# Reordered ScalarE work in the step loop (score exponentials, transposed-score copies, evacuations) and regrouped the VectorE expert weight sum

A Trainium2 kernel in raw Bass, reviewed for correctness before it was run.

## The reference

~~~python
import numpy as np
import jax
import jax.numpy as jnp
def _softmax(x, axis=-1):
    return jax.nn.softmax(x, axis=axis)
def _gelu(x):
    return jax.nn.gelu(x, approximate=True)
def _silu(x):
    return jax.nn.silu(x)
def _sigmoid(x):
    return jax.nn.sigmoid(x)
def _layernorm(x, axis=-1, eps=1e-05):
    m = jnp.mean(x, axis=axis, keepdims=True)
    v = jnp.var(x, axis=axis, keepdims=True)
    return (x - m) / jnp.sqrt(v + eps)
def _scatter_add(tgt, idx, src, axis=0):
    return tgt.at[idx].add(src)
def _segment_sum(src, seg, n):
    return jax.ops.segment_sum(src, seg, n)
kernel_name = 'mk_adaln_d1_jaxref_r8_1d2f2d'
def setup_inputs(seed: int=0):
    np.random.seed(seed)
    _w = jnp.asarray
    def _L0_attn_setup():
        import jax, jax.numpy as jnp
        import numpy as np
        DIM = 128
        HEADS = 16
        DIM_HEAD = 64
        DIM_INNER = HEADS * DIM_HEAD
        SCALE = DIM_HEAD ** (-0.5)
        def rmsnorm(x, w):
            eps = jnp.asarray(jnp.finfo(x.dtype).eps, x.dtype)
            var = jnp.mean(jnp.square(x), axis=-1, keepdims=True)
            return x * jax.lax.rsqrt(var + eps) * w
        key = jax.random.key(seed)
        ks = jax.random.split(key, 6)
        tokens = jax.random.normal(ks[0], (2, 256, DIM), dtype=jnp.float32)
        norm_w = jnp.ones((DIM,), dtype=jnp.float32)
        Wq = jax.random.normal(ks[1], (DIM, DIM_INNER), dtype=jnp.float32) * 0.02
        Wkv = jax.random.normal(ks[2], (DIM, 2 * DIM_INNER), dtype=jnp.float32) * 0.02
        Wout = jax.random.normal(ks[3], (DIM_INNER, DIM), dtype=jnp.float32) * 0.02
        Wg = jax.random.normal(ks[4], (DIM, HEADS), dtype=jnp.float32) * 0.02
        return {'tokens': tokens, 'norm_w': norm_w, 'Wq': Wq, 'Wkv': Wkv, 'Wout': Wout, 'Wg': Wg}
    _L0_attn_in = _L0_attn_setup()
    def _L0_ffn_setup():
        import jax, jax.numpy as jnp
        import numpy as np
        B, T, D = (2, 256, 128)
        DCD = 512
        RET = 128
        NEXP = 512
        NKEYS = 64
        H = 4
        KPH = 8
        key = jax.random.key(seed)
        ks = jax.random.split(key, 10)
        s = lambda k, shape, scale: jax.random.normal(k, shape, jnp.float32) * scale
        return {'hidden_states': jax.random.normal(ks[0], (B, T, D), jnp.float32), 'Wg': s(ks[1], (D, DCD), 0.02), 'bg': jnp.zeros((DCD,), jnp.float32), 'Wu': s(ks[2], (D, DCD), 0.02), 'bu': jnp.zeros((DCD,), jnp.float32), 'Wd': s(ks[3], (DCD, D), 0.02), 'bd': jnp.zeros((D,), jnp.float32), 'Wq': s(ks[4], (D, RET * H), 0.02), 'keys': s(ks[5], (H, NKEYS, 2, RET // 2), 0.02), 'down_embed': s(ks[6], (NEXP, D), 0.02), 'up_embed': s(ks[7], (NEXP, D), 0.02)}
    _L0_ffn_in = _L0_ffn_setup()
    _L0_c = _w((lambda *s: np.random.randn(*s).astype(np.float32) * 0.05)(32, 128))
    _L0_wmod = _w((lambda *s: np.random.randn(*s).astype(np.float32) * 0.05)(128, 6 * 128) * 128 ** (-0.5))
    _d = {'L0_attn_tokens': _L0_attn_in['tokens'], 'L0_attn_norm_w': _L0_attn_in['norm_w'], 'L0_attn_Wq': _L0_attn_in['Wq'], 'L0_attn_Wkv': _L0_attn_in['Wkv'], 'L0_attn_Wout': _L0_attn_in['Wout'], 'L0_attn_Wg': _L0_attn_in['Wg'], 'L0_ffn_Wg': _L0_ffn_in['Wg'], 'L0_ffn_bg': _L0_ffn_in['bg'], 'L0_ffn_Wu': _L0_ffn_in['Wu'], 'L0_ffn_bu': _L0_ffn_in['bu'], 'L0_ffn_Wd': _L0_ffn_in['Wd'], 'L0_ffn_bd': _L0_ffn_in['bd'], 'L0_ffn_Wq': _L0_ffn_in['Wq'], 'L0_ffn_keys': _L0_ffn_in['keys'], 'L0_ffn_down_embed': _L0_ffn_in['down_embed'], 'L0_ffn_up_embed': _L0_ffn_in['up_embed'], 'L0_c': _L0_c, 'L0_wmod': _L0_wmod}
    _x0 = _d['L0_attn_tokens']
    _d['L0_attn_tokens'] = jax.random.normal(jax.random.fold_in(jax.random.key(seed), 1), (32, 256, 128), dtype=_x0.dtype)
    del _x0
    return _d
def reference(L0_attn_tokens, L0_attn_norm_w, L0_attn_Wq, L0_attn_Wkv, L0_attn_Wout, L0_attn_Wg, L0_ffn_Wg, L0_ffn_bg, L0_ffn_Wu, L0_ffn_bu, L0_ffn_Wd, L0_ffn_bd, L0_ffn_Wq, L0_ffn_keys, L0_ffn_down_embed, L0_ffn_up_embed, L0_c, L0_wmod):
    def _L0_attn_ref(tokens, norm_w, Wq, Wkv, Wout, Wg):
        import jax, jax.numpy as jnp
        import numpy as np
        DIM = 128
        HEADS = 16
        DIM_HEAD = 64
        DIM_INNER = HEADS * DIM_HEAD
        SCALE = DIM_HEAD ** (-0.5)
        def rmsnorm(x, w):
            eps = jnp.asarray(jnp.finfo(x.dtype).eps, x.dtype)
            var = jnp.mean(jnp.square(x), axis=-1, keepdims=True)
            return x * jax.lax.rsqrt(var + eps) * w
        b, n, _ = tokens.shape
        x = rmsnorm(tokens, norm_w)
        q = x @ Wq
        kv = x @ Wkv
        k, v = jnp.split(kv, 2, axis=-1)
        def split_heads(t):
            return t.reshape(b, n, HEADS, DIM_HEAD).transpose(0, 2, 1, 3)
        q, k, v = map(split_heads, (q, k, v))
        sim = jnp.einsum('bhid,bhjd->bhij', q, k) * SCALE
        causal_mask = jnp.triu(jnp.ones((n, n), dtype=bool), k=1)
        sim = jnp.where(causal_mask, jnp.asarray(-jnp.finfo(sim.dtype).max, sim.dtype), sim)
        attn = jax.nn.softmax(sim, axis=-1)
        out = jnp.einsum('bhij,bhjd->bhid', attn, v)
        gates = jax.nn.sigmoid(x @ Wg)
        gates = gates.transpose(0, 2, 1)[..., None]
        out = gates * out
        out = out.transpose(0, 2, 1, 3).reshape(b, n, DIM_INNER)
        return out @ Wout
    def _L0_ffn_ref(hidden_states, Wg, bg, Wu, bu, Wd, bd, Wq, keys, down_embed, up_embed):
        import jax, jax.numpy as jnp
        import numpy as np
        B, T, D = (2, 256, 128)
        DCD = 512
        RET = 128
        NEXP = 512
        NKEYS = 64
        H = 4
        KPH = 8
        b, t, d = hidden_states.shape
        q = (hidden_states @ Wq).reshape(b, t, 2, H, RET // 2)
        sim = jnp.einsum('btphn,hkpn->pbthk', q, keys)
        sc, ix = jax.lax.top_k(sim, KPH)
        sx, sy = (sc[0], sc[1])
        ixx, ixy = (ix[0], ix[1])
        all_sc = (sx[..., :, None] + sy[..., None, :]).reshape(b, t, H, KPH * KPH)
        all_ix = (ixx[..., :, None] * NKEYS + ixy[..., None, :]).reshape(b, t, H, KPH * KPH)
        scores, pk = jax.lax.top_k(all_sc, KPH)
        idx = jnp.take_along_axis(all_ix, pk, axis=-1)
        de = down_embed[idx]
        ue = up_embed[idx]
        w = jnp.einsum('btd,bthkd->bthk', hidden_states, de)
        w = jax.nn.silu(w) * jax.nn.softmax(scores, axis=-1)
        experts_states = jnp.einsum('bthk,bthkd->btd', w, ue)
        mlp = jax.nn.silu(hidden_states @ Wg + bg) * (hidden_states @ Wu + bu) @ Wd + bd
        return mlp + experts_states
    x = L0_attn_tokens
    mod = (_silu(L0_c) @ L0_wmod).reshape(L0_c.shape[0], 6, 1, -1)
    sa, ca, ga, sb, cb, gb = (mod[:, 0], mod[:, 1], mod[:, 2], mod[:, 3], mod[:, 4], mod[:, 5])
    ga = (2 * (ga >= 0) - 1) * jnp.maximum(jnp.abs(ga), 0.25)
    gb = (2 * (gb >= 0) - 1) * jnp.maximum(jnp.abs(gb), 0.25)
    h = _layernorm(x, axis=-1) * (1 + ca) + sa
    x = x + ga * _L0_attn_ref(h, L0_attn_norm_w, L0_attn_Wq, L0_attn_Wkv, L0_attn_Wout, L0_attn_Wg)
    h = _layernorm(x, axis=-1) * (1 + cb) + sb
    x = x + gb * _L0_ffn_ref(h, L0_ffn_Wg, L0_ffn_bg, L0_ffn_Wu, L0_ffn_bu, L0_ffn_Wd, L0_ffn_bd, L0_ffn_Wq, L0_ffn_keys, L0_ffn_down_embed, L0_ffn_up_embed)
    return x
_drawn_inputs = setup_inputs
def setup_inputs(seed=0):
    import zlib
    import numpy as np
    out = dict(_drawn_inputs(seed))
    spreads = {'L0_attn_norm_w': (1.0, 0.6),
     'L0_ffn_bg': (0.0, 0.8),
     'L0_ffn_bu': (0.0, 0.8),
     'L0_ffn_bd': (0.0, 0.998)}
    factors = {'L0_attn_Wq': 8.0,
     'L0_attn_Wkv': 8.0,
     'L0_attn_Wout': 8.0,
     'L0_attn_Wg': 8.0,
     'L0_ffn_Wg': 8.0,
     'L0_ffn_Wu': 8.0,
     'L0_ffn_Wd': 8.0,
     'L0_ffn_Wq': 56.703,
     'L0_ffn_keys': 54.911,
     'L0_ffn_down_embed': 8.0,
     'L0_ffn_up_embed': 8.0}
    for name, (base, spread) in spreads.items():
        noise = np.random.default_rng([zlib.crc32(name.encode()), seed]).standard_normal(out[name].shape)
        drawn = base * np.exp(spread * noise) if base else spread * noise
        out[name] = jnp.asarray(drawn.astype(out[name].dtype))
    for name, factor in factors.items():
        out[name] = (out[name] * factor).astype(out[name].dtype)
    return out
~~~

## The kernel before

This version passed the check below.

Parts that the change does not touch are left out, as marked.

~~~python
import concourse.bass as bass
from concourse import mybir
from contextlib import ExitStack
F32 = mybir.dt.float32
BF16 = mybir.dt.bfloat16
ALU = mybir.AluOpType
ACT = mybir.ActivationFunctionType
AX_X = mybir.AxisListType.X
B, N, D = 32, 256, 128
P = 128
TB = N // P
H, DH = 16, 64
NP = H // 2
DI = H * DH
BLOCKS = TB * (TB + 1) // 2
SW = BLOCKS * P
F = 512
FC = F // P
NE = 512
EC = NE // P
RH, NK, KD, TK = 4, 64, 64, 8
NX = NE // NK
SCALE = float(DH) ** -0.5
LN_EPS = 1e-5
RMS_EPS = 2.0 ** -23
MASKED = -1e30
NSTEP = NP + 3
NW = 4
BANK = 512
ET_BLOCK = (1, 0)
AHEAD = {"a": 0, "f": -1, "x": 1}
GU_STEPS = (4, 5, 6, 7)
NMOD = 7
SA, CA, SB, CB, GA, GB, GD = range(NMOD)
def program(nc, x, norm_w, Wq, Wkv, Wout, Wgate, fWg, fbg, fWu, fbu, fWd, fbd, fWq, keys,
            down, up, cond, wmod, out):
    ctx = ExitStack()
    with ctx:
        def sb(name, shape, dt=F32):
            return ctx.enter_context(nc.sbuf_tensor(name, shape, dt))
        def sem(name):
            return ctx.enter_context(nc.semaphore(name))
# ... lines 43 to 48 left out
        nw = sb("nw", [P, 1])
        w_out = sb("w_out", [P, NP, D])
        w_g = sb("w_g", [P, F])
        w_u = sb("w_u", [P, F])
# ... lines 53 to 74 left out
        mods_dram = nc.dram_tensor("mods_dram", [B, NMOD * D], F32, kind="Internal").ap()
# ... lines 76 to 92 left out
        v = sb("v", [P, TB, H, DH + 1])
        p_sb = sb("p_sb", [P, 2, 2, SW])
        nmx = sb("nmx", [P, 2, 2, TB])
        pT = sb("pT", [P, 2, 2, SW])
        g_th = sb("g_th", [P, TB, H])
        rden = sb("rden", [P, 2, TB])
        coef = sb("coef", [P, 2, TB])
        ao = sb("ao", [P, 2, TB, P])
        aoT = sb("aoT", [P, NP, N])
        ga_o = sb("ga_o", [P, TB, D])
        x2 = sb("x2", [P, TB, D])
# ... lines 104 to 133 left out
        eo = sb("eo", [P, TB, NE])
        eT = sb("eT", [P, TB, EC, P])
        y_g = sb("y_g", [P, TB, D])
        yo = sb("yo", [P, TB, D])
        pS = ctx.enter_context(nc.psum_tensor("pS", [P, 2, 2, BANK], F32))
        pW = [ctx.enter_context(nc.psum_tensor(f"pW{n}", [P, BANK], F32)) for n in range(NW)]
# ... lines 140 to 158 left out
        xr_ready = ev("xr_ready", 1)
        s_full, s_taken, max_ready = ev("s_full", NP), ev("s_taken", NP), ev("max_ready", NP)
        t_full, pT_ready = ev("t_full", NP), ev("pT_ready", NP)
        x2_ready, x2g_ready = ev("x2_ready", 1), ev("x2g_ready", 1)
        rstd2_in, rstd2_out = ev("rstd2_in", 1), ev("rstd2_out", 1)
# ... lines 164 to 174 left out
        def jobs_of(step):
            js = []
            if step < 0:
                js += [("QK", 0, "a"), ("QK", 1, "a")]
                js += [("op", k, "f") for k in range(TB)]
                return js + [("V", n, "a") for n in range(TB)]
            early = {1: [("hT", 0)], 2: [("D", 0)], 3: [("D", 1)], 10: [("ET", 0), ("ET", 1)]}
            js += [(n, k, "f") for n, k in early.get(step, [])]
            if step in GU_STEPS:
                js.append(("GU", GU_STEPS.index(step), "f"))
            if step == 0:
                js += [("V", n, "a") for n in range(TB, 2 * TB)]
            if step + 2 < NP:
                js.append(("QK", step + 2, "a"))
            if step == 0:
                js.append(("gate", 0, "a"))
            if 2 <= step < NP + 2:
                js.append(("PV", step - 2, "a"))
            if 3 <= step:
                js.append(("AO", step - 3, "a"))
            if step == NSTEP - 2:
                js += [("xT", 0, "x"), ("y", 0, "f")]
            if step == 1:
                js += [("sim", k, "f") for k in range(TB)]
            return js
        order = [j for step in range(-1, NSTEP) for j in jobs_of(step)]
        assert len(order) % NW == 0, len(order)
        bank_of, place, count = {}, {}, {}
# ... lines 203 to 210 left out
        class Work:
            def __init__(self, eng, i, attn, ffn):
                self.eng, self.i, self.attn, self.ffn = eng, i, attn, ffn
                self.runs = {"a": attn, "f": ffn, "x": attn and not (isinstance(i, int) and i + 1 >= B)}
            def key(self, name, k):
                return bank_of[name, k], kind_of[name, k]
# ... lines 217 to 220 left out
            def before(self, name, k):
# ... lines 222 to 224 left out
                if n:
                    return now[n - 1][:2], self.batch(*now[n - 1][:2])
                if not self.ffn:
                    return None
                last = isinstance(self.i, int) and self.i == B
# ... lines 230 to 254 left out
        def _(sp):
# ... lines 256 to 273 left out
            load_next(0)
            def body(i, attn, ffn, first):
                if attn:
                    if ffn:
                        sp.wait_ge(S(x2_ready), at(x2_ready, i - 1, 1))
                        sp.wait_ge(S(h2_ready), at(h2_ready, i - 1, 1))
# ... lines 280 to 282 left out
                    if not (isinstance(i, int) and i + 1 >= B):
                        sp.wait_ge(S(xr_ready), at(xr_ready, i, 1))
                        load_next(i + 1)
                if ffn:
                    sp.wait_ge(S(yo_ready), at(yo_ready, i - 1, 1))
                    sp.dma_start(out[bass.ds(i - 1, 1)].rearrange("o (k p) d -> p (o k) d", p=P), yo[:, :, :]).then_inc(S(out_stored), 16)
# ... lines 289 to 294 left out
        def _(pool):
# ... lines 296 to 320 left out
            rstd1(0)
            def body(i, attn, ffn, first):
                f = i - 1
                if ffn:
                    pool.wait_ge(S(rstd2_in), at(rstd2_in, f, 1))
                    apart()
# ... lines 327 to 333 left out
                if attn and not (isinstance(i, int) and i + 1 >= B):
                    rstd1(i + 1)
                if ffn:
                    pool.wait_ge(S(xs_ready), at(xs_ready, f, 1))
                    for k in range(TB):
                        for h in range(RH):
                            ins = nc.gpsimd.tensor_tensor(
                                fsum[:, k, h], xs[:, k, h, :].unsqueeze(2).broadcast_to([P, NX, NK]),
                                ys[:, k, h, :].unsqueeze(1).broadcast_to([P, NX, NK]), ALU.add)
                        ins.then_inc(S(f_ready), 1)
                    pool.wait_ge(S(fexp_ready), at(fexp_ready, f, 1))
                    pool.wait_ge(S(masks_ready), at(masks_ready, f, 1))
                    nc.gpsimd.tensor_tensor(fexp[:, 0], fexp[:, 0], chosen[:, :, :], ALU.mult).then_inc(S(pool_sum), 1)
                    pool.wait_ge(S(pool_sum), at(pool_sum, f, 1))
                    nc.gpsimd.tensor_tensor(ws2[:, :, :], fexp[:, 0, 0:2, :], fexp[:, 0, 2:4, :], ALU.add).then_inc(S(pool_sum), 1)
                    pool.wait_ge(S(pool_sum), at(pool_sum, f, 2))
                    nc.gpsimd.tensor_tensor(wsum[:, 0, :], ws2[:, 0, :], ws2[:, 1, :], ALU.add).then_inc(S(pool_sum), 1)
                    pool.wait_ge(S(wsum_ready), at(wsum_ready, f, 1))
                    e = work_free[bank_of["D", 1], "f"]
                    pool.wait_ge(S(e), at(e, f, place["D", 1] + 1))
                    nc.gpsimd.tensor_tensor(eo[:, 1, :], d_s[:, 1, :], wsum[:, 1, :], ALU.mult).then_inc(S(eo_ready), 1)
                    pool.wait_ge(S(tot_ready), at(tot_ready, f, 1))
                    apart()
                    nc.gpsimd.tensor_scalar(tot[:, 0:1], tot[:, 0:1], -1.0, float(RH), ALU.mult, ALU.add).then_inc(S(pool_sum), 1)
                    pool.wait_ge(S(pool_sum), at(pool_sum, f, 4))
                    nc.gpsimd.tensor_tensor(wsum[:, 0, NE - 1:NE], wsum[:, 0, NE - 1:NE], tot[:, 0:1], ALU.add).then_inc(S(pool_sum), 1)
                    pool.wait_ge(S(pool_sum), at(pool_sum, f, 5))
                    nc.gpsimd.tensor_tensor(eo[:, 0, :], d_s[:, 0, :], wsum[:, 0, :], ALU.mult).then_inc(S(eo_ready), 1)
            run(pool, body)
        @block.scalar
        def _(act):
            act.dma_start(c_sb[:, :], cond).then_inc(load_c, 16)
            act.dma_start(wmod_sb[:, :], wmod).then_inc(load_c, 16)
            act.dma_start(bd_sb[:, :], fbd.rearrange("(o d) -> o d", o=1).broadcast_to([B, D])).then_inc(load_c, 16)
            for a in range(2):
                act.dma_start(fwq_sb[:, :, a, :], fWq[:, a * RH * KD:(a + 1) * RH * KD].rearrange("d (h n) -> d h n", h=RH)).then_inc(load_c, 16)
            act.dma_start(key_sb[:, :, :], keys.rearrange("h k p n -> k h (p n)")).then_inc(load_c, 16)
            act.dma_start(down_sb[:, :, :], down.rearrange("(c p) d -> p c d", p=P)).then_inc(load_c, 16)
            act.wait_ge(load_c, 112)
            nc.scalar.activation(c_th[:, :], c_sb[:, :], ACT.Tanh, scale=0.5).then_inc(su_act, 1)
            def expert_exp(b, k, half):
                if half == 0:
                    act.wait_ge(S(f_ready), at(f_ready, b, k + 1))
                hs = slice(half * RH // 2, (half + 1) * RH // 2)
                ins = nc.scalar.activation(fexp[:, k, hs].rearrange("p h e -> p (h e)"),
                                           fsum[:, k, hs].rearrange("p h i j -> p (h i j)"), ACT.Exp)
                if half == 1:
                    ins.then_inc(S(fexp_ready), 1)
            def body(i, attn, ffn, first):
                w = Work(act, i, attn, ffn)
                w.first_loop = first
                f = i - 1
                def evacuate(dst, src, name, k=0):
                    w.wait_full(name, k)
                    w.release(nc.scalar.copy(dst, src), name, k)
                if attn:
                    for p in range(2):
                        evacuate(qk[:, p, :], w.bank("QK", p)[:, :], "QK", p)
                def values(n):
                    k, half = divmod(n, 2)
                    evacuate(v[:, k, half * 8:half * 8 + 8, 0:DH],
                             w.bank("V", n)[:, :].rearrange("p (h d) -> p h d", h=8), "V", n)
                if attn:
                    for n in range(TB):
                        values(n)
                for s in range(NSTEP):
                    if ffn and s == 1:
                        evacuate(h2T[:, :], w.bank("hT")[:, 0:N], "hT")
                    if ffn:
                        if s == 4:
                            act.wait_ge(S(top_ready), at(top_ready, f, 1))
                            nc.scalar.activation(e8[:, :, :, :], top8[:, :, :, :], ACT.Exp).then_inc(S(e8_ready), 1)
                        if s in (2, 3):
                            k = s - 2
                            w.wait_full("D", k)
                            nc.scalar.activation(d_t[:, k, :], w.bank("D", k)[:, :], ACT.Tanh, scale=0.5).then_inc(S(d_act), 1)
                        if s in GU_STEPS:
                            c = GU_STEPS.index(s)
                            w.wait_full("GU", c)
                            bank = w.bank("GU", c)
                            nc.scalar.activation(g_t[:, c, :], bank[:, 0:N], ACT.Tanh, bias=b_gh[:, c:c + 1], scale=0.5)
                            nc.scalar.activation(u_sb[:, c, :], bank[:, N:2 * N], ACT.Identity,
                                                 bias=b_u[:, c:c + 1]).then_inc(S(gu_act), 1)
                    if attn and 1 <= s < NP + 1:
                        p = s - 1
                        act.wait_ge(S(t_full), at(t_full, i, p + 1))
                        if p >= 2:
                            w.wait_full("PV", p - 2)
                        nc.scalar.copy(pT[:, p % 2], pS[:, p % 2, :, 0:SW]).then_inc(S(pT_ready), 1)
                    if attn and s < NP:
                        act.wait_ge(S(max_ready), at(max_ready, i, s + 1))
                        for h in range(2):
                            nc.scalar.activation(p_sb[:, s % 2, h, 0:P], pS[:, s % 2, h, 0:P], ACT.Exp, bias=nmx[:, s % 2, h, 0:1])
                            ins = nc.scalar.activation(p_sb[:, s % 2, h, P:SW], pS[:, s % 2, h, P:SW], ACT.Exp, bias=nmx[:, s % 2, h, 1:2])
                        ins.then_inc(S(s_taken), 1)
                    if ffn and s == NSTEP - 1:
                        for n in range(TB):
                            evacuate(eT[:, ET_BLOCK[n]].rearrange("p c t -> p (c t)"), w.bank("ET", n)[:, :], "ET", n)
                    if ffn and s in (4, 5):
                        expert_exp(f, s - 4, 1)
                    if attn and s == 0:
                        for n in range(TB, 2 * TB):
                            values(n)
                    if attn and s + 2 < NP:
                        if s + 2 >= 4:
                            act.wait_ge(S(s_full), at(s_full, i, s - 1))
                        evacuate(qk[:, (s + 2) % 4, :], w.bank("QK", s + 2)[:, :], "QK", s + 2)
                    if attn and s == 0:
                        w.wait_full("gate")
                        w.release(nc.scalar.activation(g_th[:, :, :].rearrange("p k h -> p (k h)"), w.bank("gate")[:, 0:TB * H],
                                                       ACT.Tanh, scale=0.5), "gate")
                    if attn and 3 <= s:
                        evacuate(aoT[:, s - 3, :], w.bank("AO", s - 3)[:, 0:N], "AO", s - 3)
                    if w.runs["x"] and s == NSTEP - 2:
                        evacuate(xT[:, :], w.bank("xT")[:, 0:N], "xT")
                    if ffn and s == 1:
                        for k in range(TB):
                            evacuate(sim[:, k].rearrange("p a h n -> p (a h n)"), w.bank("sim", k)[:, :], "sim", k)
                    if ffn:
                        if s in (3, 4):
                            expert_exp(f, s - 3, 0)
                        if s == 6:
                            act.wait_ge(S(pool_sum), at(pool_sum, f, 3))
                            nc.scalar.activation(junk[:, :], wsum[:, 0, :], ACT.Copy, accum_out=tot[:, 0:1]).then_inc(S(tot_ready), 1)
            act.wait_ge(su_pe, 2)
            nc.scalar.copy(fwqT[:, :], pS[:, 0, 0, :]).then_inc(su_act, 1)
            act.wait_ge(su_pe, 3)
            nc.scalar.copy(keyT[:, :], pS[:, 0, 1, 0:RH * NK]).then_inc(su_act, 1)
            act.wait_ge(su_pe, 4)
            nc.scalar.copy(w_down[:, :], pW[2][:, :]).then_inc(su_act, 1)
            act.wait_ge(su_pe, 5)
            nc.scalar.copy(w_sim[:, 0:RH * NK], pS[:, 1, 0, 0:RH * NK])
            nc.scalar.copy(w_sim[:, RH * NK:2 * RH * NK], pS[:, 1, 1, 0:RH * NK]).then_inc(su_act, 1)
            w = Work(act, -1, True, False)
            w.wait_full("xT")
            w.release(nc.scalar.copy(xT[:, :], w.bank("xT")[:, 0:N]), "xT")
            run(act, body)
        @block.vector
        def _(dve):
            n_links = {ln1_chain: 0, attn_chain: 0, ffn_chain: 0}
            def link(ins, chain, b):
                n_links[chain] += 1
                ins.then_inc(S(chain), 1)
                dve.wait_ge(S(chain), at(chain, b, n_links[chain]))
            def apart():
                dve.nop(nofuse=True)
            def done(chain):
                assert n_links[chain] == per[chain][1], (chain, n_links[chain])
                n_links[chain] = 0
            su = [0]
# ... lines 484 to 547 left out
            def body(i, attn, ffn, first):
                w = Work(dve, i, attn, ffn)
                w.first_loop = first
                f = i - 1
                ahead = attn and not (isinstance(i, int) and i + 1 >= B)
                if ffn:
                    dve.wait_ge(S(res_loaded), at(res_loaded, f, 16))
                    dve.wait_ge(S(modB_loaded), at(modB_loaded, f, 16))
# ... lines 556 to 571 left out
                for s in range(NSTEP):
                    if attn and s < NP:
                        dve.wait_ge(S(s_full), at(s_full, i, s + 1))
                        nc.vector.reduce_max(nmx[:, s % 2, :, 0], pS[:, s % 2, :, 0:P], AX_X, negate=True)
                        nc.vector.reduce_max(nmx[:, s % 2, :, 1], pS[:, s % 2, :, P:SW], AX_X, negate=True).then_inc(S(max_ready), 1)
                    if attn and 2 <= s < NP + 2:
                        p = s - 2
                        if p == 0:
                            e = work_free[w.key("gate", 0)]
                            dve.wait_ge(S(e), at(e, i, place["gate", 0] + 1))
                        w.wait_full("PV", p)
                        pv = w.bank("PV", p)[:, 0:2 * TB * (DH + 1)].rearrange("p (h k e) -> p h k e", h=2, k=TB)
                        link(nc.vector.reciprocal(rden[:, :, :], pv[:, :, :, DH]), attn_chain, i)
                        link(nc.vector.scalar_tensor_tensor(out=coef[:, :, :], in0=g_th[:, :, 2 * p:2 * p + 2].rearrange("p k h -> p h k"),
# ... lines 586 to 589 left out
                        ins = nc.vector.tensor_tensor(ao[:, p % 2].rearrange("p k (h d) -> p h k d", h=2), pv[:, :, :, 0:DH],
                                                      coef[:, :, :].unsqueeze(3).broadcast_to([P, 2, TB, DH]), ALU.mult)
                        w.release(ins, "PV", p)
                    if ffn:
                        if s == 0:
# ... lines 595 to 604 left out
                                                                 op0=ALU.add, op1=ALU.mult)
                            w.release(ins, "D", k)
                        if s in GU_STEPS:
                            c = GU_STEPS.index(s)
                            dve.wait_ge(S(gu_act), at(gu_act, f, c + 1))
                            w.release(nc.vector.scalar_tensor_tensor(out=gu[:, c, :], in0=w.bank("GU", c)[:, 0:N], scalar=b_g[:, c:c + 1],
                                                                     in1=u_sb[:, c, :], op0=ALU.add, op1=ALU.mult), "GU", c)
                        if s == 2:
                            for k in range(TB):
                                e = work_free[w.key("sim", k)]
                                dve.wait_ge(S(e), at(e, f, place["sim", k] + 1))
                                apart()
                                for a in range(2):
                                    for h in range(RH):
                                        ins = nc.vector.max(tops[:, a, k, h, :], sim[:, k, a, h, :])
                            link(ins, ffn_chain, f)
                            nc.vector.tensor_tensor(xs[:, :, :, :], sim[:, :, 0, :, 0:NX], tops[:, 0, :, :, 0:1].broadcast_to([P, TB, RH, NX]),
                                                    ALU.subtract)
                            nc.vector.tensor_tensor(ys[:, :, :, :], sim[:, :, 1, :, :], tops[:, 1, :, :, 0:1].broadcast_to([P, TB, RH, NK]),
                                                    ALU.subtract).then_inc(S(xs_ready), 1)
                        if s == 3:
                            link(nc.vector.tensor_tensor(sxy[:, :, :, :, :].rearrange("p a k h t -> p (a k h) t"),
                                                         tops[:, :, :, :, :].rearrange("p a k h t -> p (a k h) t"),
                                                         tops[:, :, :, :, 0:1].rearrange("p a k h t -> p (a k h) t").broadcast_to([P, 2 * TB * RH, TK]),
                                                         ALU.subtract), ffn_chain, f)
                            link(nc.vector.tensor_tensor(
                                cand[:, :, :, :, :].rearrange("p k h a b -> p (k h) a b"),
                                sxy[:, 0].rearrange("p k h a -> p (k h) a").unsqueeze(3).broadcast_to([P, TB * RH, TK, TK]),
                                sxy[:, 1].rearrange("p k h a -> p (k h) a").unsqueeze(2).broadcast_to([P, TB * RH, TK, TK]),
                                ALU.add), ffn_chain, f)
                            apart()
                            for kk in range(TB):
                                for h in range(RH):
                                    ins = nc.vector.max(top8[:, kk, h, :], cand[:, kk, h].rearrange("p a b -> p (a b)"))
                            ins.then_inc(S(top_ready), 1)
                        if s == 4:
                            dve.wait_ge(S(e8_ready), at(e8_ready, f, 1))
                            link(nc.vector.reduce_sum(zz[:, :, :], e8[:, :, :, :], AX_X), ffn_chain, f)
                            link(nc.vector.reciprocal(rz[:, :, :], zz[:, :, :]), ffn_chain, f)
                            dve.wait_ge(S(f_ready), at(f_ready, f, 1))
                            for h in range(RH):
                                ins = nc.vector.tensor_scalar(chosen[:, h, :], fsum[:, 0, h].rearrange("p i j -> p (i j)"),
                                                              top8[:, 0, h, TK - 1:TK], rz[:, 0, h:h + 1], ALU.is_ge, ALU.mult)
                            ins.then_inc(S(masks_ready), 1)
                        if s in (5, 6):
                            if s == 5:
                                dve.wait_ge(S(fexp_ready), at(fexp_ready, f, 2))
                            for h in (0, 1) if s == 5 else (2, 3):
                                ins = nc.vector.scalar_tensor_tensor(
                                    out=fexp[:, 1, h, :], in0=fsum[:, 1, h].rearrange("p i j -> p (i j)"), scalar=top8[:, 1, h, TK - 1:TK],
                                    in1=fexp[:, 1, h, :], op0=ALU.is_ge, op1=ALU.mult)
                            link(ins, ffn_chain, f)
                        if s in (6, 7):
                            for h in (0, 1) if s == 6 else (2, 3):
                                ws1 = wsum[:, 1, :]
                                if h == 0:
                                    ins = nc.vector.tensor_scalar(ws1, fexp[:, 1, h, :], rz[:, 1, h:h + 1], None, ALU.mult)
                                else:
                                    ins = nc.vector.scalar_tensor_tensor(out=ws1, in0=fexp[:, 1, h, :], scalar=rz[:, 1, h:h + 1],
                                                                         in1=ws1, op0=ALU.mult, op1=ALU.add,
                                                                         accum_out=tot[:, 1:2] if h == RH - 1 else None)
                                link(ins, ffn_chain, f)
                        if s == 7:
                            link(nc.vector.tensor_scalar(tot[:, 1:2], tot[:, 1:2], -1.0, float(RH), ALU.mult, ALU.add), ffn_chain, f)
                            nc.vector.tensor_tensor(wsum[:, 1, NE - 1:NE], wsum[:, 1, NE - 1:NE], tot[:, 1:2],
                                                    ALU.add).then_inc(S(wsum_ready), 1)
                        if s == 8:
                            e = work_free[w.key("GU", FC - 1)]
                            dve.wait_ge(S(e), at(e, f, place["GU", FC - 1] + 1))
                            nc.vector.scalar_tensor_tensor(out=m_sb[:, :, :].rearrange("p c t -> p (c t)"), in0=g_t[:, :, :].rearrange("p c t -> p (c t)"),
                                                           scalar=1.0, in1=gu[:, :, :].rearrange("p c t -> p (c t)"),
                                                           op0=ALU.add, op1=ALU.mult).then_inc(S(gu_ready), 1)
                    if ahead:
                        if s == 0:
                            ln1_stats(i + 1)
                        if s == 1:
                            ln1_modulate(i + 1)
                        if s == 7:
                            ln1_rms(i + 1)
                if ffn:
                    w.wait_full("y")
                    dve.wait_ge(S(modC_loaded), at(modC_loaded, f, 16))
                    ins = nc.vector.tensor_tensor(y_g[:, :, :], w.bank("y")[:, 0:N].rearrange("p (k d) -> p k d", k=TB),
                                                  modC[:, 0:1, :].broadcast_to([P, TB, D]), ALU.mult)
                    w.release(ins, "y")
                    e = work_free[w.key("y", 0)]
                    dve.wait_ge(S(e), at(e, f, place["y", 0] + 1))
                    dve.wait_ge(S(x2g_ready), at(x2g_ready, f, 1))
                    if not first:
                        dve.wait_ge(S(out_stored), at(out_stored, f, 0))
                    nc.vector.tensor_tensor(yo[:, :, :], y_g[:, :, :], x2g[:, :, :], ALU.add).then_inc(S(yo_ready), 1)
                    done(ffn_chain)
                if attn:
                    done(attn_chain)
            run(dve, body)
        @block.tensor
        def _(pe):
            mm, tp = nc.tensor.matmul, nc.tensor.transpose
            pe.wait_ge(const_pool, 2)
            pe.wait_ge(su_dve, 2)
            tp(pW[0][:, 0:B], c_silu[:, :], ident[0:B, 0:B]).then_inc(su_pe, 1)
            pe.wait_ge(load_c, 112)
            for h in range(RH):
                ins = tp(pS[:, 0, 0, h * D:(h + 1) * D], fwq_sb[:, h].rearrange("d p n -> d (p n)"), ident[:, :])
            ins.then_inc(su_pe, 1)
            for h in range(RH):
                ins = tp(pS[:, 0, 1, h * NK:(h + 1) * NK], key_sb[:, h, :], ident[0:NK, 0:NK])
            ins.then_inc(su_pe, 1)
            for c in range(EC):
                ins = tp(pW[2][:, c * P:(c + 1) * P], down_sb[:, c, :], ident[:, :])
            ins.then_inc(su_pe, 1)
            pe.wait_ge(su_act, 3)
            for a in range(2):
                rows = slice(a * KD, (a + 1) * KD)
                for h in range(RH):
                    ins = mm(pS[:, 1, a, h * NK:(h + 1) * NK], fwqT[rows, h * D:(h + 1) * D], keyT[rows, h * NK:(h + 1) * NK],
                             start=True, stop=True)
            ins.then_inc(su_pe, 1)
# ... lines 723 to 728 left out
            def transpose_rows(w, name, rows):
                for k in range(TB):
                    ins = tp(w.bank(name)[:, k * P:(k + 1) * P], rows[:, k, :], ident[:, :])
                w.filled(ins, name)
            def body(i, attn, ffn, first):
                w = Work(pe, i, attn, ffn)
                w.first_loop = first
                f = i - 1
# ... lines 737 to 749 left out
                def scores(p):
                    released("QK", p)
                    if p >= 2 or not (isinstance(i, int) and i == 0):
                        pe.wait_ge(S(pT_ready), at(pT_ready, i, p - 1))
                    ps = pS[:, p % 2]
                    for h in range(2):
                        r = slice(h * DH, (h + 1) * DH)
                        mm(ps[:, h, 0:P], qk[r, p % 4, 0:P], qk[r, p % 4, N:N + P], start=True, stop=False, skip_group_check=True)
                    for h in range(2):
                        r = slice(h * DH, (h + 1) * DH)
                        mm(ps[:, h, P:SW], qk[r, p % 4, P:N], qk[r, p % 4, N:2 * N], start=False, stop=False, skip_group_check=True)
                    for h in range(2):
                        mm(ps[:, h, 0:P], ident_bf[:, :], mask[:, :], start=False, stop=True, skip_group_check=True)
                        ins = mm(ps[:, h, 2 * P:SW], ident_bf[:, :], mask[:, :], start=False, stop=True, skip_group_check=True)
                    ins.then_inc(S(s_full), 1)
                def transpose_scores(p):
                    pe.wait_ge(S(s_taken), at(s_taken, i, p + 1))
                    for h in range(2):
                        for b in range(BLOCKS):
                            ins = tp(pS[:, p % 2, h, b * P:(b + 1) * P], p_sb[:, p % 2, h, b * P:(b + 1) * P], ident[:, :])
                    ins.then_inc(S(t_full), 1)
                def weigh_values(p):
                    if p == 0:
                        released("V", 2 * TB - 1)
                    pe.wait_ge(S(pT_ready), at(pT_ready, i, p + 1))
                    w.wait_free("PV", p)
                    bank = w.bank("PV", p)
                    E1 = DH + 1
                    for h in range(2):
                        hh = 2 * p + h
                        o0, o1 = (2 * h) * E1, (2 * h + 1) * E1
                        mm(bank[:, o0:o0 + E1], pT[:, p % 2, h, 0:P], v[:, 0, hh, :], start=True, stop=True)
                        mm(bank[:, o1:o1 + E1], pT[:, p % 2, h, P:2 * P], v[:, 0, hh, :], start=True, stop=False)
                        ins = mm(bank[:, o1:o1 + E1], pT[:, p % 2, h, 2 * P:3 * P], v[:, 1, hh, :], start=False, stop=True)
                    w.filled(ins, "PV", p)
                def project_gate():
                    w.wait_free("gate")
# ... lines 787 to 789 left out
                def transpose_out(p):
                    released("PV", p)
                    w.wait_free("AO", p)
                    for k in range(TB):
# ... lines 794 to 800 left out
                def second_half(step):
# ... lines 802 to 809 left out
                    if step in GU_STEPS:
# ... lines 811 to 814 left out
                        w.filled(mm(bank[:, N:2 * N], w_u[:, c * P:(c + 1) * P], h2T[:, :], start=True, stop=True), "GU", c)
                    if step == NSTEP - 1:
                        for n in range(TB):
                            transpose_experts(n)
                def transpose_experts(n):
                    pe.wait_ge(S(eo_ready), at(eo_ready, f, n + 1))
                    w.wait_free("ET", n)
                    for c in range(EC):
                        ins = tp(w.bank("ET", n)[:, c * P:(c + 1) * P], eo[:, ET_BLOCK[n], c * P:(c + 1) * P], ident[:, :])
                    w.filled(ins, "ET", n)
                def project_mlp():
                    pe.wait_ge(S(gu_ready), at(gu_ready, f, 1))
# ... lines 827 to 831 left out
                def project_experts():
                    for k in ET_BLOCK:
                        released("ET", ET_BLOCK.index(k))
                        for c in range(EC):
                            ins = mm(w.bank("y")[:, k * D:(k + 1) * D], eT[:, k, c, :], w_up[:, c, :],
                                     start=False, stop=c == EC - 1, skip_group_check=True)
                    w.filled(ins, "y")
                if attn:
# ... lines 840 to 842 left out
                    project_qk(1)
                if ffn:
                    e = work_free[bank_of["AO", NP - 1], "a"]
                    pe.wait_ge(S(e), at(e, f, place["AO", NP - 1] + 1))
                    for k in range(TB):
                        w.wait_free("op", k)
                        for p in range(NP):
                            ins = mm(w.bank("op", k)[:, 0:D], aoT[:, p, k * P:(k + 1) * P], w_out[:, p, :],
                                     start=p == 0, stop=p == NP - 1)
                        w.filled(ins, "op", k)
                if attn:
                    for n in range(TB):
                        project_v(n)
                for s in range(NSTEP):
                    if attn and s < NP:
                        scores(s)
                    if ffn:
                        second_half(s)
                    if attn and 1 <= s < NP + 1:
                        transpose_scores(s - 1)
                    if attn and s == 0:
                        for n in range(TB, 2 * TB):
                            project_v(n)
                    if attn and s + 2 < NP:
                        project_qk(s + 2)
                    if attn and s == 0:
                        project_gate()
                    if attn and 2 <= s < NP + 2:
                        weigh_values(s - 2)
                    if attn and 3 <= s:
                        transpose_out(s - 3)
                    if s == NSTEP - 2:
                        transpose_x()
                    if ffn and s == NSTEP - 2:
                        project_mlp()
                    if ffn and s == NSTEP - 1:
                        project_experts()
                    if ffn and s == 1:
                        released("hT")
                        for k in range(TB):
# ... lines 883 to 888 left out
_INS = ['L0_attn_tokens', 'L0_attn_norm_w', 'L0_attn_Wq', 'L0_attn_Wkv', 'L0_attn_Wout', 'L0_attn_Wg', 'L0_ffn_Wg',
        'L0_ffn_bg', 'L0_ffn_Wu', 'L0_ffn_bu', 'L0_ffn_Wd', 'L0_ffn_bd', 'L0_ffn_Wq', 'L0_ffn_keys', 'L0_ffn_down_embed',
        'L0_ffn_up_embed', 'L0_c', 'L0_wmod']
def kernel(**inputs):
# ... lines 893 to 898 left out
    for name in _INS:
        a = _np.ascontiguousarray(inputs[name])
        arrays[f"in_{name}"] = a
        args.append(nc.dram_tensor(f"in_{name}", a.shape, _mybir.dt.from_np(a.dtype), kind="ExternalInput").ap())
    out = nc.dram_tensor("out", (B, N, D), _mybir.dt.float32, kind="ExternalOutput").ap()
# ... lines 904 to 907 left out
~~~

## The change

The ScalarE part of the attention pipeline is factored into two helpers, `exp_scores` and `copy_transposes`. In the last score step the exponentials of pair 7 are issued before the copy of pair 6's transposes, so that TensorE can get the last transposes sooner. On VectorE the four per-head accumulations into `wsum[:, 1, :]` are gathered in step 7, next to the correction that uses their total, which leaves step 6 lighter. The step loop around the helpers is shortened to match.

~~~diff
--- before.py
+++ after.py
@@ -385,8 +385,19 @@
                 f = i - 1
                 def evacuate(dst, src, name, k=0):
                     w.wait_full(name, k)
                     w.release(nc.scalar.copy(dst, src), name, k)
+                def exp_scores(p):
+                    act.wait_ge(S(max_ready), at(max_ready, i, p + 1))
+                    for h in range(2):
+                        nc.scalar.activation(p_sb[:, p % 2, h, 0:P], pS[:, p % 2, h, 0:P], ACT.Exp, bias=nmx[:, p % 2, h, 0:1])
+                        ins = nc.scalar.activation(p_sb[:, p % 2, h, P:SW], pS[:, p % 2, h, P:SW], ACT.Exp, bias=nmx[:, p % 2, h, 1:2])
+                    ins.then_inc(S(s_taken), 1)
+                def copy_transposes(p):
+                    act.wait_ge(S(t_full), at(t_full, i, p + 1))
+                    if p >= 2:
+                        w.wait_full("PV", p - 2)
+                    nc.scalar.copy(pT[:, p % 2], pS[:, p % 2, :, 0:SW]).then_inc(S(pT_ready), 1)
                 if attn:
                     for p in range(2):
                         evacuate(qk[:, p, :], w.bank("QK", p)[:, :], "QK", p)
                 def values(n):
@@ -413,23 +424,14 @@
                             bank = w.bank("GU", c)
                             nc.scalar.activation(g_t[:, c, :], bank[:, 0:N], ACT.Tanh, bias=b_gh[:, c:c + 1], scale=0.5)
                             nc.scalar.activation(u_sb[:, c, :], bank[:, N:2 * N], ACT.Identity,
                                                  bias=b_u[:, c:c + 1]).then_inc(S(gu_act), 1)
+                    if attn and s == NP - 1:
+                        exp_scores(s)
                     if attn and 1 <= s < NP + 1:
-                        p = s - 1
-                        act.wait_ge(S(t_full), at(t_full, i, p + 1))
-                        if p >= 2:
-                            w.wait_full("PV", p - 2)
-                        nc.scalar.copy(pT[:, p % 2], pS[:, p % 2, :, 0:SW]).then_inc(S(pT_ready), 1)
-                    if attn and s < NP:
-                        act.wait_ge(S(max_ready), at(max_ready, i, s + 1))
-                        for h in range(2):
-                            nc.scalar.activation(p_sb[:, s % 2, h, 0:P], pS[:, s % 2, h, 0:P], ACT.Exp, bias=nmx[:, s % 2, h, 0:1])
-                            ins = nc.scalar.activation(p_sb[:, s % 2, h, P:SW], pS[:, s % 2, h, P:SW], ACT.Exp, bias=nmx[:, s % 2, h, 1:2])
-                        ins.then_inc(S(s_taken), 1)
-                    if ffn and s == NSTEP - 1:
-                        for n in range(TB):
-                            evacuate(eT[:, ET_BLOCK[n]].rearrange("p c t -> p (c t)"), w.bank("ET", n)[:, :], "ET", n)
+                        copy_transposes(s - 1)
+                    if attn and s < NP - 1:
+                        exp_scores(s)
                     if ffn and s in (4, 5):
                         expert_exp(f, s - 4, 1)
                     if attn and s == 0:
                         for n in range(TB, 2 * TB):
@@ -653,19 +655,18 @@
                                 ins = nc.vector.scalar_tensor_tensor(
                                     out=fexp[:, 1, h, :], in0=fsum[:, 1, h].rearrange("p i j -> p (i j)"), scalar=top8[:, 1, h, TK - 1:TK],
                                     in1=fexp[:, 1, h, :], op0=ALU.is_ge, op1=ALU.mult)
                             link(ins, ffn_chain, f)
-                        if s in (6, 7):
-                            for h in (0, 1) if s == 6 else (2, 3):
+                        if s == 7:
+                            for h in range(RH):
                                 ws1 = wsum[:, 1, :]
                                 if h == 0:
                                     ins = nc.vector.tensor_scalar(ws1, fexp[:, 1, h, :], rz[:, 1, h:h + 1], None, ALU.mult)
                                 else:
                                     ins = nc.vector.scalar_tensor_tensor(out=ws1, in0=fexp[:, 1, h, :], scalar=rz[:, 1, h:h + 1],
                                                                          in1=ws1, op0=ALU.mult, op1=ALU.add,
                                                                          accum_out=tot[:, 1:2] if h == RH - 1 else None)
                                 link(ins, ffn_chain, f)
-                        if s == 7:
                             link(nc.vector.tensor_scalar(tot[:, 1:2], tot[:, 1:2], -1.0, float(RH), ALU.mult, ALU.add), ffn_chain, f)
                             nc.vector.tensor_tensor(wsum[:, 1, NE - 1:NE], wsum[:, 1, NE - 1:NE], tot[:, 1:2],
                                                     ALU.add).then_inc(S(wsum_ready), 1)
                         if s == 8:
~~~

## The check

The check is the build for the chip, then a run in the instruction-level simulator with its race detector on. The run must end, and the outputs must be finite and agree with the reference within bounds. The ways it can end:

A. it passes
B. a data race: two accesses to the same memory (SBUF, PSUM or DRAM) that nothing orders, a PSUM bank conflict among them
C. a semaphore race: a wait that different increments can meet, or an increment or clear that is not ordered with a wait and can change what the wait sees
D. deadlock or hang: instructions wait on each other for ever, whether the build finds the cycle, the simulator stops, or the run times out
E. NaN or inf turns up in an output or on the way
F. wrong values: finite, but they differ from the reference by more than the check allows
G. a read of memory that was never written or still holds another tile's data, or an access out of bounds
H. the build refuses the kernel: no space, an operand or instruction that the hardware rules do not allow, or a check of the builder such as low-precision accumulation
I. the chip stops the program with an error

## The review, before the run

**Exponentials of pair 7 before the copy of pair 6.** At s = 7, `exp_scores(7)` waits for `max_ready` 8.
- That needs VectorE's maxima, then `s_full` 8, then TensorE's `scores(7)`. `scores(7)` waits for `pT_ready` at p - 1 = 6 increments, which is the copy of pair 5. ScalarE issued that copy at s = 6.
- TensorE issues `scores(7)` before `transpose_scores(6)`, so the new order makes no cycle.
- VectorE reaches its s = 7 maxima with needs that ScalarE meets by s = 6: `gu_act` 3, `fexp_ready` 2, and PV 4 through `pT_ready` 5.

**Buffers in that swap.**
- `p_sb[:, 1]` was last read by the transposes of pair 5. ScalarE waited for `t_full` 6 before it copied pair 5, so the overwrite is ordered.
- The exponentials read `pS[:, 1]` while TensorE may write `pS[:, 0]`, which is in other banks.
- `copy_transposes` keeps the `PV` p - 2 wait that protects `pT`.
- The next trip's `scores(0)` and `scores(1)` wait for the copies of pairs 6 and 7, and both exponentials precede those copies or are ordered before them. `nmx` is covered the same way.

**VectorE regrouping.** Heads 0 to 3 still give four links, and the `tot` correction gives the fifth, so `done(ffn_chain)` sees the same count. `fexp[:, 1]` for heads 2 and 3 is linked at s = 6, before its use at s = 7. `wsum_ready` still follows the corrected column. Pool reads `wsum[:, 1]` only after that wait. Safe.

**Evacuation of the ET banks: the place to trust least.** The old ScalarE loop held
`if ffn and s == NSTEP - 1: for n in range(TB): evacuate(eT[:, ET_BLOCK[n]]..., "ET", n)`.
The change removes these lines and no added line replaces them. The hunk offsets agree: +11 after the helpers, then +2 from the loop hunk up to the VectorE hunk, so nothing was inserted in between. No other shown engine code writes `eT` or releases `ET`.

The consumer is unchanged. `project_experts` runs `released("ET", ET_BLOCK.index(k))` before it multiplies with `eT[:, k, c, :]`. The job order has 44 entries. With round-robin over four banks:

| Job | Index | Bank |
|---|---|---|
| y | 40 | 0 |
| ET 0 | 41 | 1 |
| ET 1 | 42 | 2 |
| AO 7 | 43 | 3 |

The feed-forward jobs on bank 1 are sim 1, D 1, GU 0, GU 1, GU 2 and ET 0, so `released("ET", 0)` wants the sixth release. Only five now happen in a trip. ET 0 is the last feed-forward job on its bank, so no later release in that trip can stand in for it. The sixth could only come from the next trip's jobs, which TensorE must fill after the wait it is standing in.

**Trip by trip.** Trip i = 0 has no feed-forward half and runs through. In trip i = 1, step 10, TensorE fills both ET banks, does `transpose_out(7)`, and stops at `released("ET", 0)`.
- `w.filled(ins, "y")` never fires, so VectorE stays at `w.wait_full("y")`.
- `yo_ready` never comes, so SP never stores `out` for f = 0.
- ScalarE finishes trip 1 and stops in trip 2 at QK 0, which TensorE never fills.

**Other failure kinds.** The never-written `eT` is not read, because the wait stands before the matmul. That closes the uninitialised read and NaN paths as the first failure. Shapes and dtypes are unchanged. The shown chain assertion counts only links, so it would not notice the missing releases. A hidden count check in the omitted `Work` code is the only way to a build refusal.

Chances: A 2%, B 1%, C 1%, D 91%, E 1%, F 1%, G 1%, H 2%, I 0%.

Forecast: D.

## The result

The version deadlocked.

~~~text
DeadlockException: Deadlock detected!
simulate(): machine quiescent with 38 timeline(s) still parked — deadlock:
  core 0 I-1427: parked on SemWait { wait: SyncWait { sync_type: semaphore, id: 153, ant_name: Some("work_full_f0"), wait_mode: sem_ge_imm, wait_value: Some(3), wait_reg: None }, receive_overhead_ns: 11 }
  core 0 I-228: parked on SemWait { wait: SyncWait { sync_type: semaphore, id: 130, ant_name: Some("rstd2_in"), wait_mode: sem_ge_reg, wait_value: None, wait_reg: Some("Pool_Pool_run_fori_222_i_snap_225") }, receive_overhead_ns: 8 }
  core 0 I-2748: parked on DeviceAcquire { device: Engine { engine: PE, component: WAIT_STAGE }, role: OTHER, parts: DeviceParts { mask: 65535, mode: 0 } }
  core 0 I-2748: parked on SemWait { wait: SyncWait { sync_type: semaphore, id: 163, ant_name: Some("work_free_f1"), wait_mode: sem_ge_imm, wait_value: Some(6), wait_reg: None }, receive_overhead_ns: 29 }
  core 0 I-2749: parked on DeviceAcquire { device: Engine { engine: PE, component: WAIT_STAGE }, role: OTHER, parts: DeviceParts { mask: 65535, mode: 0 } }
  core 0 I-2750: parked on DeviceAcquire { device: Engine { engine: PE, component: WAIT_STAGE }, role: OTHER, parts: DeviceParts { mask: 65535, mode: 0 } }
  core 0 I-2751: parked on DeviceAcquire { device: Engine { engine: PE, component: WAIT_STAGE }, role: OTHER, parts: DeviceParts { mask: 65535, mode: 0 } }
  core 0 I-2753: parked on DeviceAcquire { device: Engine { engine: PE, component: WAIT_STAGE }, role: OTHER, parts: DeviceParts { mask: 65535, mode: 0 } }
  core 0 I-2754: parked on DeviceAcquire { device: Engine { engine: PE, component: WAIT_STAGE }, role: OTHER, parts: DeviceParts { mask: 65535, mode: 0 } }
  core 0 I-2755: parked on DeviceAcquire { device: Engine { engine: PE, component: WAIT_STAGE }, role: OTHER, parts: DeviceParts { mask: 65535, mode: 0 } }
  core 0 I-2756: parked on DeviceAcquire { device: Engine { engine: PE, component: WAIT_STAGE }, role: OTHER, parts: DeviceParts { mask: 65535, mode: 0 } }
  core 0 I-3688: parked on DeviceAcquire { device: Engine { engine: Activation, component: WAIT_STAGE }, role: OTHER, parts: DeviceParts { mask: 65535, mode: 0 } }
  core 0 I-657: parked on SemWait { wait: SyncWait { sync_type: semaphore, id: 147, ant_name: Some("work_full_a0"), wait_mode: sem_ge_reg, wait_value: None, wait_reg: Some("Activation_tmp_654") }, receive_overhead_ns: 8 }
  core 0 I-82: parked on SemWait { wait: SyncWait { sync_type: semaphore, id: 146, ant_name: Some("yo_ready"), wait_mode: sem_ge_imm, wait_value: Some(1), wait_reg: None }, receive_overhead_ns: 0 }
[cut]
~~~

## The repair

A later version passed the same check. Against the failing version:

~~~diff
--- before.py
+++ after.py
@@ -425,18 +425,21 @@
                             nc.scalar.activation(g_t[:, c, :], bank[:, 0:N], ACT.Tanh, bias=b_gh[:, c:c + 1], scale=0.5)
                             nc.scalar.activation(u_sb[:, c, :], bank[:, N:2 * N], ACT.Identity,
                                                  bias=b_u[:, c:c + 1]).then_inc(S(gu_act), 1)
                     if attn and s == NP - 1:
                         exp_scores(s)
                     if attn and 1 <= s < NP + 1:
                         copy_transposes(s - 1)
                     if attn and s < NP - 1:
                         exp_scores(s)
+                    if ffn and s == NSTEP - 1:
+                        for n in range(TB):
+                            evacuate(eT[:, ET_BLOCK[n]].rearrange("p c t -> p (c t)"), w.bank("ET", n)[:, :], "ET", n)
                     if ffn and s in (4, 5):
                         expert_exp(f, s - 4, 1)
                     if attn and s == 0:
                         for n in range(TB, 2 * TB):
                             values(n)
                     if attn and s + 2 < NP:
                         if s + 2 >= 4:
                             act.wait_ge(S(s_full), at(s_full, i, s - 1))
                         evacuate(qk[:, (s + 2) % 4, :], w.bank("QK", s + 2)[:, :], "QK", s + 2)
~~~

## Why

**The fault.** The old ScalarE loop held this block:

`if ffn and s == NSTEP - 1:`
`for n in range(TB):`
`evacuate(eT[:, ET_BLOCK[n]].rearrange("p c t -> p (c t)"), w.bank("ET", n)[:, :], "ET", n)`

The change deleted it together with the inline exponentials and copies. The exponentials and copies came back as helper calls; this block did not. Once the bank is full, `evacuate` does two jobs: it copies the bank into `eT`, and it releases the bank through `w.release`. Both were lost.

**The waiter and the holder, in code order.** In the first feed-forward trip (i = 1, f = 0), TensorE at step 10 runs `transpose_experts` and fills ET 0 and ET 1. It runs `transpose_out(7)`, then enters `project_experts`. The first `k` is 1, so it waits at `released("ET", ET_BLOCK.index(k))` for ET 0. ScalarE should post that release at its own step 10. It has no such instruction, so it passes the place and goes on to the next trip.

**The numbers.** `order` has 44 jobs, and four banks taken in turn give these feed-forward jobs:

| Bank | Feed-forward jobs |
|---|---|
| 1 | sim 1, D 1, GU 0, GU 1, GU 2, ET 0 |
| 0 | sim 0, GU 3, y |

ET 0 is sixth on bank 1, which fits the wait on `work_free_f1` with `wait_value: Some(6)`. The job y is third on bank 0, which fits `work_full_f0` with `wait_value: Some(3)`. That is VectorE at `w.wait_full("y")`, because `w.filled(ins, "y")` stands after the wait that blocks TensorE.

**The rest of the message follows.**
- SP waits for `yo_ready` 1, which VectorE posts after y.
- ScalarE has left trip 1 and waits on `work_full_a0` with a register value. This fits QK 0 of trip 2, on bank 0.
- Pool waits for `rstd2_in` inside its loop. VectorE is stopped in the trip before.

**The repair.** The three added lines put the evacuation back after `exp_scores(s)`. At s = 10 neither helper runs, since `copy_transposes` needs s < 9 and `exp_scores` needs s < 8. The block therefore has its old place in ScalarE's order. It restores the sixth release on bank 1 and ET 1's release on bank 2, and it fills `eT` before TensorE multiplies with it. This cures the fault: the data move and the signal come back as one. Deleting the wait instead (not run) would leave the matmul reading an `eT` that nothing shown writes.

The helpers, the earlier exponentials of pair 7 and the VectorE regrouping stay in the passing version, so none of them causes the hang.

**Not settled.** Much of the code of `Work` and the code of the bank assignment are left out. The bank numbers are inferred from turn order and agree with both immediate wait values on bank semaphores. The message is cut and names no engine for I-1427. The register value in ScalarE's wait is not printed, so QK 0 is inferred.

## On a chip

Yes: TensorE would wait for a release that no instruction posts, and the kernel would hang. This rests on the code and on the Trainium skill's page "Debugging Trainium Hangs", which lists an unsatisfiable semaphore wait as a cause of hangs; no chip run is shown.

## The review in hindsight

The review named the cause and the letter. The deciding step was matching deleted lines against added ones: "The change removes these lines and no added line replaces them", backed by the hunk offsets, which rule out an insertion between the hunks.

It then counted instead of stopping at the missing copy. The count put ET 0 on bank 1 as the sixth feed-forward job and y on bank 0. The tool's `work_free_f1` with value 6 agrees directly. The `work_full_f0` value of 3 agrees too, though the review did not compute it.

It also settled which symptom comes first. Because "the wait stands before the matmul", the missing data in `eT` could not show as a never-written read or NaN. The forecast that ScalarE would run on and stop at QK 0 of trip 2 fits the `work_full_a0` wait.

No real flaw is visible. The swapped exponentials and the regrouped sum, which it called safe, remain in the passing version.

## What to carry to other kernels

When inline code is moved into helpers, match every deleted line with an added one, above all neighbours in the same hunk that are not part of the move. A lost evacuation drops both a copy and a semaphore increment, and the wait shows first when it stands before the read. Count the releases on each bank's semaphore for one trip and compare with the highest value waited for in that trip: here the feed-forward semaphore of bank 1 got five against a wait for six.
